# A change to a kernel

A Trainium2 kernel in raw Bass. Each change is traced through the code before it is run; then its result is given, and at the end why.

## The inputs

The reference program's inputs, by name, type and shape:

~~~text
x: float32 [3125, 256]
src: int32 [100000]
dst: int32 [100000]
edge_attr_3: float32 [100000, 3]
edge_attr_4: float32 [100000, 4]
edge_attr_8: float32 [100000, 8]
edge_weight: float32 [100000]
L0_gnn_W6: float32 [256, 256]
L0_gnn_b6: float32 [256]
L0_gnn_W7: float32 [256, 256]
L0_gnn_b7: float32 [256]
L0_gnn_Wp: float32 [256, 256]
L0_gnn_bp: float32 [256]
L1_gnn_w1_s: float32 [64, 64]
L1_gnn_w1_v: float32 [64, 64]
L1_gnn_wsc_s: float32 [64, 64]
L1_gnn_wsc_v: float32 [64, 64]
L1_gnn_w2_s: float32 [128, 64]
L1_gnn_w2_v: float32 [128, 64]
L1_gnn_fc_w1: float32 [8, 64]
L1_gnn_fc_w2: float32 [64, 64]
L1_gnn_fc_w3: float32 [64, 256]
L1_gnn_g_s: float32 [64]
L1_gnn_g_v: float32 [64]
L2_gnn_W: float32 [256, 256]
L2_gnn_a_src: float32 [8, 32]
L2_gnn_a_dst: float32 [8, 32]
L2_gnn_edge_W: float32 [256, 3]
L2_gnn_edge_b: float32 [256]
L2_gnn_bias: float32 [256]
L3_gnn_W: float32 [256, 256]
L3_gnn_b: float32 [256]
~~~

## The kernel

This version passes the check below. Parts that the changes do not touch are left out, as marked.

~~~python
from contextlib import ExitStack
import numpy as np
import concourse.bass as bass
from concourse import mybir
F32, I32, BF16 = mybir.dt.float32, mybir.dt.int32, mybir.dt.bfloat16
ALU, ACT, AX = mybir.AluOpType, mybir.ActivationFunctionType, mybir.AxisListType
def up(n, m):
    return -(-n // m) * m
P = 128
N, E, D = 3125, 100000, 256
NB = -(-N // P)
NPAD = NB * P
LAST = N - (NB - 1) * P
BJ = 16
EJ = up(-(-E // P), BJ)
EF = E - (P - 1) * EJ
PADS = EJ - EF
H, HD = 8, 32
MUL = 64
NCD = up((E + (P - 1) * NB) // P, 8)
GS = 2
NUS = up((E + (GS * P - 1) * NB) // (GS * P), 16)
NCS = NUS * GS
RD, RS = 8, 16
# ... lines 25 to 27 left out
TW = D + H
# ... lines 29 to 34 left out
    def n(self, k):
        return self.base + k
# ... lines 37 to 41 left out
    def s(self, c, ring):
        return self.sems[c % ring]
    def n(self, c, ring):
        return self.base[c % ring] + 16 * (c // ring + 1)
# ... lines 46 to 50 left out
        self.eng, self.regs, self.row, self.top, self.first = eng, regs, row, top, None
# ... lines 52 to 56 left out
def program(nc, t, out):
    with ExitStack() as ctx:
        v, a, pe, g, sp = nc.vector, nc.scalar, nc.tensor, nc.gpsimd, nc.sync
# ... lines 60 to 70 left out
        def dram(name, shape, dt=F32):
# ... lines 72 to 74 left out
        ps = [ctx.enter_context(nc.psum_tensor(f"bank{i}", [P, 512], F32))[:, :] for i in range(8)]
        rec_d_dram, rec_s_dram = dram("rec_d", (P * NCD + PADS, RD)), dram("rec_s", (P * NCS + PADS, RS))
# ... lines 77 to 82 left out
        din_dram = dram("din_dram", (NB, P))
# ... lines 84 to 87 left out
        ident, iota = sb("ident", P), sb("iota", P)
        lane = sb("lane", 1)
        rec_d = sb("rec_d_sb", NCD * RD)
        big = sb("big", NCS * RS)
        acc = sb("acc", 2 * NCD * H)
# ... lines 93 to 95 left out
        deg_d, deg_s = sb("deg_d", 2 * NB), sb("deg_s", 2 * NB)
# ... lines 97 to 104 left out
        def cut(buf, at, n, *dims):
            r = buf[:, at:at + n]
            if len(dims) == 2:
                r = r.rearrange("p (a b) -> p a b", a=dims[0])
            if len(dims) == 3:
                r = r.rearrange("p (a b c) -> p a b c", a=dims[0], b=dims[1])
            return r
# ... lines 112 to 119 left out
        def by_rank(table):
            rows_in = table.shape[0] - PADS
            return table[0:rows_in].rearrange("(p c) r -> p (c r)", p=P)
        v_step, a_step = signal("vector_step"), signal("scalar_step")
        def then_v(ins):
            ins.then_inc(v_step.s, 1)
            v_step.over(1)
            v.wait_ge(v_step.s, v_step.n(0))
        def drained(ins):
            v.drain()
# ... lines 130 to 134 left out
        def meet():
            for eng in (v, a, pe, g):
                eng.drain().then_inc(met.s, 1)
# ... lines 138 to 159 left out
        scattered_s, scattered_d, deg_kept = signal("scattered_s"), signal("scattered_d"), signal("degrees_kept")
        src_i = idx_s[:, 0:EJ]
        at = [0]
# ... lines 163 to 200 left out
        sums = ring[:, o:o + BJ * NB]
        picked_rows = sums.rearrange("p (j k) -> p j k", j=BJ)
        o += BJ * NB
        earlier = ring[:, o:o + 4 * BJ]
# ... lines 205 to 225 left out
        ones, before = small[:, 0:P], small[:, P:2 * P]
# ... lines 227 to 239 left out
        DIN = 9600
        def prepare_pool():
# ... lines 242 to 248 left out
            g.memset(pad_s.rearrange("p (c r) -> p c r", r=RS)[:, :, S_SL], -1.0).then_inc(made.s, 1)
# ... lines 250 to 276 left out
        def load_lanes(buf, name, j0, nj, landed):
            for p0, part in lane_rows(name, j0, nj):
                sp.dma_start(buf[p0:p0 + part.shape[0], 0:part.shape[1]], part).then_inc(landed.s, 16)
        def prepare_sync():
# ... lines 281 to 287 left out
            sp.dma_start(rec_s_dram[0:P * NCS].rearrange("(p n c) r -> p n (c r)", p=P, n=RS),
                         rows(pad_s, RS, NCS)).then_inc(prefilled.s, 16)
# ... lines 290 to 298 left out
            sp.dma_start(key_dram[6 * P:EJ], turned_key[0:EJ - 6 * P, 6 * P:7 * P]).then_inc(key_out.s, 16)
            sp.wait_ge(key_out.s, 32)
            for b in range(NBATCH):
                if b >= 2:
                    sp.wait_ge(bcast_used.s, bcast_used.n(b - 1))
                sp.dma_start(bcast[b % 2].rearrange("p j e -> p (j e)"),
                             key_dram[b * BJ:(b + 1) * BJ].rearrange("(o j) p -> o (j p)", o=1)
                             .to_broadcast([P, BJ * P])).then_inc(bcast_in.s(b, 2), 16)
# ... lines 307 to 312 left out
        def prepare_scalar():
# ... lines 314 to 316 left out
            for part in range(QUARTERS):
                js = slice(part * EH, (part + 1) * EH)
                landed += 16 * 3 * (3 if part * EH < EF else 2)
                a.wait_ge(attrs_in.s, landed)
                a.copy(stage_s[:, js, S_SH:S_SH + 4], ea4_raw).then_inc(attrs_staged.s, 1)
                a.copy(stage_s[:, js, S_EA:S_EA + 8], ea8_raw).then_inc(attrs_staged.s, 1)
                a.copy(stage_d[:, js, D_EA:D_EA + 3], ea3_raw).then_inc(attrs_staged.s, 1)
                a.copy(stage_d[:, js, D_W], w_raw[:, js]).then_inc(attrs_staged.s, 1)
            for b in range(NBATCH):
                a.wait_ge(step_done.s, step_done.n(b + 1))
                a.copy(snap[b % 2].rearrange("p j k -> p (j k)"), ps[2 + b % 2][:, 0:(BJ + 1) * NB]
                       ).then_inc(prefix_kept.s, 1)
                for half in range(2):
                    ins = a.copy(lane_hot[b % 2][half].rearrange("p j e -> p (j e)"), hot_bank[half])
# ... lines 331 to 356 left out
        def rank_tensor(b):
# ... lines 358 to 363 left out
            pe.matmul(bank[:, 0:nk * NB].rearrange("p (j k) -> p j k", j=nk), ident, rows(carry, nk, NB),
# ... lines 365 to 371 left out
            for half in range(2):
                for q in range(HT):
                    ins = pe.transpose(hot_bank[half][:, q * P:(q + 1) * P], hot_lo[b % 2][:, half * HT + q, :],
# ... lines 375 to 384 left out
        def prepare_tensor():
# ... lines 386 to 388 left out
            for q in range(7):
                width = min(P, EJ - q * P)
                ins = pe.transpose(key_bank[q // 4][0:width, (q % 4) * P:(q % 4 + 1) * P],
                                   key_f[:, q * P:q * P + width], ident)
# ... lines 393 to 422 left out
        def block_starts_vector():
# ... lines 424 to 426 left out
            drained(v.tensor_scalar(base, firsts, float(GS * P), None, ALU.mult))
        def block_places_vector(b):
            js = slice(b * BJ, (b + 1) * BJ)
# ... lines 430 to 436 left out
            table_rows(0, js, b, NCS)
        def count_vector(k, b):
            js, hi = slice(b * BJ, (b + 1) * BJ), hot_hi[2 + k]
            v.tensor_tensor(cnt_lo[b % 2][k], rows(iota_p, BJ, P), lanes(key_lo[k][:, js], BJ, P), ALU.is_equal)
            drained(v.tensor_tensor(hi, rows(iota_p[:, 0:NB], BJ, NB), lanes(key_hi[k][:, js], BJ, NB), ALU.is_equal))
            v.tensor_tensor(cnt_w[b % 2][k], hi.rearrange("p j (o k) -> p j o k", o=1).to_broadcast([P, BJ, 4, NB]),
                            w_part[:, :, js].rearrange("p s (j o) -> p j s o", o=1).to_broadcast([P, BJ, 4, NB]),
# ... lines 444 to 448 left out
        def unit_starts(unit, counted_edges, ends):
            drained(v.tensor_scalar(units_i, counted_edges, float(unit - 1), None, ALU.add))
            drained(v.tensor_scalar(units_i, units_i, unit.bit_length() - 1, None, ALU.logical_shift_right))
            drained(v.tensor_copy(units, units_i))
            drained(v.tensor_tensor_scan(ends, units, zeros.to_broadcast([P, NB]), 0.0, ALU.add, ALU.add))
            drained(v.tensor_tensor(firsts, ends, units, ALU.subtract))
        def start_vector():
            drained(v.tensor_copy(nodes, deg_d_first[:, NB:2 * NB]))
            v.drain().then_inc(totals.s, 1)
            v.wait_ge(offsets_in.s, 1)
            unit_starts(P, ps[0][:, 5 * NB:6 * NB], ends_d)
            drained(v.tensor_scalar(start, firsts, float(P), None, ALU.mult))
            v.tensor_tensor(start, start, ps[0][:, 4 * NB:5 * NB], ALU.add).then_inc(start_ready.s, 1)
        def rank_vector(b):
            js = slice(b * BJ, (b + 1) * BJ)
# ... lines 464 to 475 left out
        def rows_vector(b):
            v.drain()
# ... lines 478 to 482 left out
            table_rows(1, slice(b * BJ, (b + 1) * BJ), b, NCD)
        def table_rows(k, js, b, chunks):
# ... lines 485 to 490 left out
            if padded < BJ:
                n = BJ - padded
                drained(v.tensor_scalar(place[:, 0:n], iota[:, 0:n], float(P * chunks + b * BJ + padded - EF), pad_lane,
                                       ALU.add, ALU.mult))
                drained(v.tensor_tensor(place_hi[:, padded:BJ], place_hi[:, padded:BJ], place[:, 0:n], ALU.add))
            v.scalar_tensor_tensor(out=row_of[k][:, js], in0=place_lo, scalar=float(chunks), in1=place_hi,
                                   op0=ALU.mult, op1=ALU.add).then_inc(rows_ready.s, 1)
        def bucket_numbers(nb, j, number, ends, out_i):
# ... lines 499 to 501 left out
            return v.tensor_scalar(out_i[:, 0:j], bucket_of[:, 0:j], float(nb - 1), None, ALU.min)
        def count_fields_vector():
# ... lines 504 to 517 left out
            v.drain().then_inc(fields_staged.s, 1)
        def prepare_vector():
            for buf in (src_i, dst_i):
                v.memset(buf[:, EF:EJ], 4095)
            v.memset(w_raw[:, EF:EJ], 0.0)
            v.drain().then_inc(consts.s, 1)
# ... lines 524 to 529 left out
            v.tensor_scalar(ident, iota, lane[:, 0:1], None, ALU.is_equal)
            v.tensor_scalar(before, iota, lane[:, 0:1], None, ALU.is_gt)
            v.tensor_scalar(at_or_behind, iota, lane[:, 0:1], -1.0, ALU.is_le, ALU.mult)
            v.tensor_scalar(pad_lane, lane, float(P - 1), None, ALU.is_equal)
# ... lines 534 to 536 left out
            v.drain().then_inc(consts.s, 1)
# ... lines 538 to 543 left out
            v.drain().then_inc(consts.s, 1)
# ... lines 545 to 548 left out
            v.drain().then_inc(fields_staged.s, 1)
            block_starts_vector()
            v.wait_ge(key_turned.s, 1)
            for q in range(7):
                width = min(P, EJ - q * P)
# ... lines 554 to 567 left out
                        count_vector(k, b - 2)
            v.wait_ge(counted_used.s, 2)
            degrees_vector(0, deg_s)
            degrees_vector(1, deg_d_first)
            start_vector()
            for b in range(NBATCH + 3):
                if b < NBATCH:
                    rank_vector(b)
                if b >= 3:
                    rows_vector(b - 3)
            v.wait_ge(number_made.s, 2)
            bucket_numbers(NB, JS, number_s, ends_s, bucket_i).then_inc(numbers_ready.s, 1)
            v.drain()
            bucket_numbers(NB, JD, number_d, ends_d, block_i).then_inc(numbers_ready.s, 1)
# ... lines 582 to 588 stand in the diff
        o += 2 * P
        h1 = cut(acc, o, 2 * 512, 2, 512)
# ... lines 591 to 605 stand in the diff
        rec_turned, rec_kept = signal("rec_turned"), signal("rec_kept")
        first_done, first_act = signal("first_done"), signal("first_act")
        second_done, second_act = signal("second_done"), signal("second_act")
        third_done, w_kept = signal("third_done"), signal("w_kept")
# ... lines 610 to 626 stand in the diff
                             t["L1_gnn_fc_w1"]).then_inc(fc_in.s, 16)
            for k in range(2):
                sp.dma_start(fc2[k * MUL:(k + 1) * MUL, k * MUL:(k + 1) * MUL],
                             t["L1_gnn_fc_w2"]).then_inc(fc_in.s, 16)
# ... lines 631 to 636 stand in the diff
                        sp.wait_ge(rec_turned.s, n - 2)
                        sp.wait_ge(w_kept.s, 8 * (n - 2))
                    sp.dma_start(rec_b[:, n % 3, :], by_rank(rec_s_dram)[:, n * P:(n + 1) * P]
                                 ).then_inc(rec_b_in.s(n, 3), 16)
                i = n - 2
                if i >= 0:
# ... lines 643 to 711 stand in the diff
                    i = c // 8
# ... lines 713 to 719 stand in the diff
                    a.wait_ge(third_done.s, c + 1)
                    if k == 0:
# ... lines 722 to 741 stand in the diff
        table_out, col_turned, col_kept = signal("table_out"), signal("col_turned"), signal("col_kept")
        col_product, col_ended = signal("col_product"), signal("col_ended")
        var_ready, root_ready = signal("var_ready"), signal("root_ready")
        table_ready, weights_in = signal("table_ready"), signal("weights_in")
        stats = ring[:, 5000:5000 + NB * 6].rearrange("p (b s) -> p b s", s=6)
        mv = ring[:, 5200:5200 + NB * 2].rearrange("p (b s) -> p b s", s=2)
        rstd = ring[:, 5300:5300 + NB]
        def root_scalar(buf):
            a.wait_ge(var_ready.s, var_ready.n(1))
            a.activation(buf, buf, ACT.Sqrt).then_inc(root_ready.s, 1)
            var_ready.over(1)
        def reciprocal_of_root(buf):
            v.wait_ge(root_ready.s, root_ready.n(1))
# ... lines 755 to 769 left out
        def write_table(table, view):
            sp.wait_ge(table_ready.s, table_ready.n(1))
            sp.dma_start(table.rearrange("(b p) k -> p b k", p=P), view).then_inc(table_out.s, 16)
            table_ready.over(1)
            table_out.over(16)
# ... lines 775 to 778 left out
        def linear_tensor(view, weight, width=D):
            for n in range(NB + 2):
                if n < NB:
                    if n >= 4:
                        pe.wait_ge(col_kept.s, col_kept.n(n - 3))
                    for k in range(2):
                        ins = pe.transpose(ps[n % 4][:, k * P:(k + 1) * P], view[:, n, k * P:(k + 1) * P], ident)
# ... lines 786 to 795 left out
        def linear_keep(b):
# ... lines 797 to 799 left out
            a.copy(turned[:, b % 4, :], ps[b % 4][:, 0:D]).then_inc(col_kept.s, 1)
# ... lines 801 to 813 left out
        x_zeroed, x_in, rec_in = signal("x_zeroed"), signal("x_in"), signal("rec_in")
        hot_made, din_picked, normed = signal("hot_made"), signal("din_picked"), signal("normed")
        norm_squared, norm_rooted = signal("norm_squared"), signal("norm_rooted")
        weighed, summed, added = signal("weighed"), signal("summed"), signal("added")
# ... lines 818 to 821 left out
        staged = cut(big, 0, NB * TW, NB, TW)
        acc0 = cut(acc, 0, NB * D, NB, D)
        xg = cut(big, NB * TW, RG * TW, RG, TW)
        onehot = cut(acc, NB * D, 16 * P, 16, P)
# ... lines 826 to 829 left out
        row_parts = [acc[:, NB * D + k * 3 * NT * P // 2:NB * D + (k + 1) * 3 * NT * P // 2].bitcast(BF16)
# ... lines 831 to 837 left out
        def rows_tensor():
            pe.wait_ge(rec_in.s, 16)
            for f, where in enumerate(row_fields):
                for g_i in range(NT):
                    c0 = last_chunk(g_i)
                    ins = pe.transpose(ps[2 * f + g_i // 4][:, g_i % 4 * P:(g_i % 4 + 1) * P],
                                       recd3[:, c0:c0 + P, where], ident)
                ins.then_inc(rows_turned.s, 1)
        def rows_vector_parts():
            for f in range(4):
# ... lines 848 to 862 left out
                v.drain().then_inc(rows_split.s, 1)
# ... lines 864 to 874 left out
        def first_sync():
# ... lines 876 to 881 left out
            sp.dma_start(rec_d, by_rank(rec_d_dram)).then_inc(rec_in.s, 16)
# ... lines 883 to 888 left out
        def first_pool():
            g.wait_ge(table_out.s, table_out.n(0))
            g.wait_ge(rec_in.s, 16)
            for c in range(NCD):
                if c >= RG and c % 2 == 0:
                    g.wait_ge(summed.s, summed.n((c - RG) // 2 + 1))
# ... lines 895 to 898 left out
        def first_vector():
# ... lines 900 to 905 left out
            v.wait_ge(rec_in.s, 16)
            rows_vector_parts()
            v.wait_ge(din_in.s, 16)
            blk1, blk2 = Numbers(v, regs_v, blk_d_row, NB - 1), Numbers(v, regs_v2, blk_d_row, NB - 1)
            for n in range(NCD + 24):
# ... lines 911 to 918 left out
                if 0 <= c < NCD:
# ... lines 920 to 924 left out
                    ins = v.tensor_tensor(picked[:, c % 8, :], dst_hot[i % 4][:, c % 8, :],
                                          acc[:, bass.ds(blk2.at(c) * P + DIN, P)], ALU.mult)
# ... lines 927 to 944 left out
                if c >= 0:
                    if c % 2 == 0:
                        v.wait_ge(summed.s, summed.n(c // 2 + 1))
                    if c >= 1:
                        v.wait_ge(added.s, added.n(c))
                    here = acc[:, bass.ds(blk1.at(c) * D, D)]
                    v.tensor_tensor(here, here, half_bank(c), ALU.add).then_inc(added.s, 1)
        def first_scalar():
            for n in range(NCD + 12):
# ... lines 954 to 960 left out
                if c >= 0:
# ... lines 962 to 965 left out
                    if c >= 16 and c % 2 == 0:
                        a.wait_ge(summed.s, summed.n(c // 2 - 7))
                    ins = a.mul(onehot[:, c % 16, :], dst_hot[c // 8 % 4][:, c % 8, :], norm[:, c:c + 1])
                    if c % 2 == 1:
                        ins.then_inc(weighed.s, 1)
        def half_bank(c):
            return ps[c // 2 % 8][:, c % 2 * D:c % 2 * D + D]
        def first_tensor():
            rows_tensor()
            pe.wait_ge(rows_split.s, 4)
            for c in range(NCD):
                pe.wait_ge(gathered.s(c, RG), gathered.n(c, RG))
                if c % 2 == 0:
                    pe.wait_ge(weighed.s, weighed.n(c // 2 + 1))
                    if c >= 16:
                        pe.wait_ge(added.s, added.n(c - 14))
                pe.matmul(half_bank(c), onehot[:, c % 16, :], xg[:, c % RG, 0:D], start=True, stop=True)
                if c % 2 == 1:
                    pe.drain().then_inc(summed.s, 1)
        first_sync()
        first_pool()
        first_vector()
        first_scalar()
        first_tensor()
        gathered.over(NCD, RG)
        weighed.over(NCD // 2)
# ... lines 992 to 1006 stand in the diff
        hg = cut(ring, 0, R2 * D, R2, D)
        hot20 = cut(acc, NB * D, 20 * P, 20, P)
        def gather_pool(slot, table, index, count, ring_len):
            g.wait_ge(table_out.s, table_out.n(0))
            for c in range(count):
                if c >= ring_len and c % 2 == 0:
                    g.wait_ge(summed.s, summed.n((c - ring_len) // 2 + 1))
                g.indirect_dma_start(
                    out=slot[:, c % ring_len, :], out_offset=None, in_=table,
                    in_offset=bass.IndirectOffsetOnAxis(ap=index(c), axis=0)).then_inc(gathered.s(c, ring_len), 16)
# ... lines 1017 to 1023 stand in the diff
                    ins = v.tensor_scalar(hot20[:, n % 20, :], iota, recd3[:, n, D_DL:D_DL + 1], norm[:, n:n + 1],
# ... lines 1025 to 1059 stand in the diff
            load(wsc[:, MUL:2 * MUL], t["L1_gnn_wsc_v"])
            load(w2[:, 0:MUL], t["L1_gnn_w2_s"])
# ... lines 1062 to 1071 stand in the diff
        added.over(NCD // 2)
        meet()
        h7 = acc0
        linear_tensor(acc0, w7)
        linear_scalar()
        then_v(relu_bias_vector(h7, b7))
        linear_over()
        meet()
        def residual_vector():
            for b in range(NB):
                v.wait_ge(col_product.s, col_product.n(b + 1))
                v.tensor_tensor(x3[:, b, :], x3[:, b, :], ps[4 + b % 4][:, 0:D], ALU.add).then_inc(col_ended.s, 1)
                v.wait_ge(col_ended.s, col_ended.n(b + 1))
                ins = v.tensor_tensor(x3[:, b, :], x3[:, b, :], bp, ALU.add)
# ... lines 1086 to 1093 left out
        acc1 = cut(acc, 0, NB * 512, NB, 512)
        turned1 = cut(ring, 0, 1024, 2, 512)
        neg_sl = norm[:, 0:NCS]
        keys_kept = signal("keys_kept")
        def vector_parts(bank, b):
            for q in range(4):
                part = x3[:, b, 0:MUL] if q == 0 else x3[:, b, MUL + q - 1:4 * MUL:3]
                ins = pe.transpose(bank[0:MUL, q * P:(q + 1) * P], part, ident)
# ... lines 1102 to 1123 left out
        def y_scalar():
            for b in range(NB):
# ... lines 1126 to 1128 left out
                a.copy(turned1[0:MUL, b % 2, :], ps[b % 2][0:MUL, :]).then_inc(col_kept.s, 1)
        def y_vector():
            v.wait_ge(rec_in.s, 32)
# ... lines 1132 to 1141 left out
            v.drain().then_inc(table_ready.s, 1)
# ... lines 1143 to 1148 left out
        v.wait_ge(table_out.s, table_out.n(0))
# ... lines 1150 to 1160 left out
        assert o <= ring.shape[1]
# ... lines 1162 to 1169 left out
        wq_in = again(fc_in, 16 * 18)
        def third_sync():
# ... lines 1172 to 1178 left out
            for c in range(NCS):
# ... lines 1180 to 1187 left out
        def third_pool():
            for n in range(NCS + 6):
                if n < NCS:
# ... lines 1191 to 1200 left out
        def third_scalar():
            a.wait_ge(keys_kept.s, 1)
            for n in range(NCS + 7):
                c = n - 7
                if c >= 0:
# ... lines 1206 to 1209 left out
                    for d in range(3):
                        ins = a.mul(dots[:, c % 2, d * MUL:(d + 1) * MUL], vectors[:, d * MUL:(d + 1) * MUL],
# ... lines 1212 to 1214 left out
                if 0 <= c < NCS:
                    i, hot = c // 4, oh1[c // 4 % 2]
                    if c % 4 == 0 and i >= 2:
                        a.wait_ge(summed.s, summed.n(4 * i - 4))
                    ins = a.activation(hot[:, c % 4, :], iota, ACT.Abs, bias=neg_sl[:, c:c + 1])
                    if c % 4 == 3:
                        then_a(ins)
                        a.activation(hot, hot, ACT.Relu, bias=1.0, scale=-1.0).then_inc(hot_made.s, 1)
        def third_vector():
            then_v(v.memset(acc, 0.0))
            blk = Numbers(v, regs_v, blk_s_row, NB - 1)
            for n in range(NCS + 3):
                c = n
                if c < NCS:
# ... lines 1229 to 1234 left out
                    if c >= 2:
                        v.wait_ge(summed.s, summed.n(c - 1))
# ... lines 1237 to 1245 left out
                if c >= 0 and c % GS == GS - 1:
                    u = c // GS
                    v.wait_ge(summed.s, summed.n(c + 1))
                    if u >= 1:
                        v.wait_ge(added.s, added.n(u))
                    here = acc[:, bass.ds(blk.at(u) * 512, 512)]
                    v.tensor_tensor(here, here, ps[6 + u % 2], ALU.add).then_inc(added.s, 1)
        def third_tensor():
            for c in range(NCS):
# ... lines 1255 to 1261 left out
                if c % GS == 0 and u >= 2:
                    pe.wait_ge(added.s, added.n(u - 1))
                pe.matmul(ps[6 + u % 2], oh1[c // 4 % 2][:, c % 4, :], mid[:, c % 2, 0:512],
                          start=(c % GS == 0), stop=(c % GS == GS - 1)).then_inc(summed.s, 1)
# ... lines 1266 to 1271 left out
        gathered.over(NCS, RY)
        w_rows_in.over(NCS, W1)
        summed.over(NCS)
        added.over(NUS)
        hot_made.over(NCS // 4)
        meet()
        o1 = cut(big, 0, NB * D, NB, D)
# ... lines 1279 to 1282 left out
        def output_tensor():
            for n in range(NB + 1):
                if n < NB:
                    if n >= 2:
                        pe.wait_ge(col_kept.s, col_kept.n(n - 1))
                    for q in range(4):
                        at1 = 3 * P if q == 0 else (q - 1) * P
                        pe.transpose(ps[4 * (n % 2)][:, q * P:(q + 1) * P], acc1[:, n, at1:at1 + P], ident)
# ... lines 1291 to 1300 left out
        def output_scalar():
            root_scalar(dn)
            for n in range(NB + 2):
                if n < NB:
# ... lines 1305 to 1307 left out
                    a.copy(turned_a[:, n % 2, :], ps[4 * (n % 2)])
                    a.copy(turned_x[0:MUL, n % 2, :], ps[4 * (n % 2) + 1][0:MUL, :]).then_inc(col_kept.s, 1)
# ... lines 1310 to 1320 left out
        def output_vector():
            v.tensor_scalar(dn, deg_s[:, NB:2 * NB], 1.0, None, ALU.max).then_inc(var_ready.s, 1)
            reciprocal_of_root(dn)
            then_v(v.tensor_scalar(dn, dn, float(1.0 / np.sqrt(2.0 * MUL)), None, ALU.mult))
# ... lines 1325 to 1353 left out
        alpha, amax = cut(acc, 0, NCD * H, NCD, H), cut(acc, NCD * H, NCD * H, NCD, H)
        source = cut(acc, 0, NB * TW, NB, TW)
        big_b = big.bitcast(BF16)
# ... lines 1357 to 1360 left out
        hmask, cmask, h_of = big[:, o:o + H], big[:, o + H:o + H + 16], big[:, o + 24:o + 24 + P]
        o += 24 + P
        amat = cut(big, o + 4, 32, 2, 16)
        first_lane, last_lane, ones_row = (big[:, o + 36 + k:o + 37 + k] for k in range(3))
        assert o + 39 <= big.shape[1]
        wexp = wts[:, 1280:1280 + P].bitcast(BF16)
        step = wts[:, 1408:1408 + P]
# ... lines 1368 to 1412 left out
        def attention_scalar():
            for n in range(NB + 3):
# ... lines 1415 to 1417 left out
                if b >= 0:
                    a.wait_ge(col_product.s, col_product.n(b + 1))
                    a.copy(source[:, b, :], ps[4 + b % 4][:, 0:TW])
                    a.copy(heads[:, b, 0, :], ps[4 + b % 4][:, H:LW2]).then_inc(source_kept.s, 1)
            a.drain().then_inc(table_ready.s, 1)
            a.wait_ge(ends_spread.s, ends_spread.n(1))
            for k, buf in enumerate((first_bc, last_bc)):
                for half in range(2):
                    a.copy(buf[:, half * CH:(half + 1) * CH], ps[2 * k + half][:, 0:CH]).then_inc(ends_kept.s, 1)
        def attention_vector():
# ... lines 1428 to 1433 left out
            v.drain().then_inc(ends_flags.s, 1)
# ... lines 1435 to 1441 left out
            v.drain().then_inc(amat_made.s, 1)
# ... lines 1443 to 1447 left out
            v.drain().then_inc(att_kept.s, 1)
# ... lines 1449 to 1468 left out
        def attention_constants_vector():
# ... lines 1470 to 1472 left out
            v.drain()
            for edges in ea_t:
                ins = v.tensor_scalar(edges, edges, ones_row, None, ALU.add)
            v.drain().then_inc(edges_cleared.s, 1)
# ... lines 1477 to 1495 left out
            v.drain().then_inc(consts_made.s, 1)
# ... lines 1497 to 1507 left out
        both = cut(ring, o, 2 * P, 2, P)
# ... lines 1509 to 1533 left out
        v.wait_ge(table_out.s, table_out.n(0))
# ... lines 1535 to 1566 left out
        def logits_tensor():
            blk = Numbers(pe, regs_t, blk_d_row, NB - 1)
            pe.wait_ge(consts_made.s, consts_made.n(1))
            for n in range(NCD + 24):
# ... lines 1571 to 1596 left out
                for i in range(NBT):
                    end = min(16 * i + 15, NCD - 1)
                    parts = in_batch(i) * H
                    if n == end + 4:
# ... lines 1601 to 1603 left out
                        pe.transpose(ps[5][0:parts, 0:P], alpha[:, 16 * i:16 * i + parts // H, :]
                                     .rearrange("p c h -> p (c h)"), ident).then_inc(logits_turned.s, 1)
# ... lines 1606 to 1613 left out
        def logits_scalar():
            a.wait_ge(consts_made.s, consts_made.n(1))
            for n in range(NCD + 16):
# ... lines 1617 to 1622 left out
                for i in range(NBT):
# ... lines 1624 to 1631 left out
                    if n == min(16 * i + 6, NCD + 1):
# ... lines 1633 to 1635 left out
                        a.copy(turns[0:parts, i % 2, 0:P], ps[6][0:parts, 0:P]).then_inc(turns_kept.s, 1)
# ... lines 1637 to 1649 left out
        def logits_vector():
# ... lines 1651 to 1657 left out
            for n in range(NCD + 16):
# ... lines 1659 to 1671 left out
                if 0 <= c < NCD:
                    v.drain()
                    v.tensor_reduce(reds[:, c % 32, :], prod3[:, c % 3, :].rearrange("p (h d) -> p h d", h=H), AX.X,
                                    ALU.add)
                for i in range(NBT):
                    end = min(16 * i + 15, NCD - 1)
                    parts = in_batch(i) * H
                    if n == end + 2:
                        here = alpha[:, 16 * i:end + 1, :]
                        r0 = 16 * (i % 2)
                        v.drain()
# ... lines 1683 to 1685 left out
                    if n == end + 8:
                        v.wait_ge(logits_turned.s, logits_turned.n(i + 1))
                        v.wait_ge(turns_kept.s, turns_kept.n(i + 1))
                        if i >= 1:
                            v.drain()
                        v.tensor_tensor_scan(forth[0:parts, :], turns[0:parts, i % 2, 0:P], ps[5][0:parts, 0:P], -BIG,
                                             ALU.add, ALU.max).then_inc(maxed.s, 1)
                        v.drain()
# ... lines 1694 to 1732 left out
        def weighted_rows(eng, c):
            eng.wait_ge(exps.s, exps.n(c // 4 + 1))
            eng.wait_ge(spill.s(c, RB), spill.n(c, RB))
            if c >= 8:
                eng.wait_ge(summed.s, summed.n(c - 7))
# ... lines 1738 to 1743 left out
        def sums_scalar():
            a.copy(ident_b3, ident)
            a.copy(away_b[:, 0, :], off_first).then_inc(aways_made.s, 1)
            for n in range(NCD + 6):
                if n < NCD and n % 4 == 0:
                    i, hot = n // 4, oh3[n // 4 % OH3]
                    if i >= OH3:
                        a.wait_ge(summed.s, summed.n(4 * (i - OH3) + 4))
# ... lines 1752 to 1754 left out
                    a.activation(hot, hot, ACT.Relu, bias=1.0, scale=-1.0).then_inc(hot_made.s, 1)
                c = n - 6
                if c >= 0 and c % 4 == 3:
                    i = c // 4
                    a.wait_ge(lowered.s, lowered.n(1 if 4 * i + 4 <= CH else 2))
                    if i >= 2:
                        a.wait_ge(summed.s, summed.n(4 * i - 4))
# ... lines 1762 to 1766 left out
        def sums_tensor():
# ... lines 1768 to 1771 left out
            for k in range(4 * H):
                half, h, reach = k // (2 * H), k // 2 % H, (fwd, bwd)[k % 2]
# ... lines 1774 to 1776 left out
                pe.matmul(ps[k % 8][:, 0:CH], lanes(ident[0:H, h:h + 1], 1, P)[:, 0, :],
                          reach[:, half * CH:(half + 1) * CH], start=False, stop=True).then_inc(carry_spread.s, 1)
            pe.wait_ge(carry_used.s, carry_used.n(4 * H))
            pe.wait_ge(accs_zeroed.s, accs_zeroed.n(1))
            for c in range(NCD):
                pe.wait_ge(hot_made.s, hot_made.n(c // 4 + 1))
                pe.wait_ge(msgs_v.s, msgs_v.n(c + 1))
                if c >= 8:
                    pe.wait_ge(added.s, added.n(c - 7))
                pe.matmul(ps[c % 8][:, 0:TW], oh3[c // 4 % OH3][:, c % 4, :], msg[:, c % 8, :],
                          start=True, stop=True).then_inc(summed.s, 1)
        def carry_vector():
# ... lines 1789 to 1794 left out
            v.drain().then_inc(carried.s, 1)
            k = 0
            for half in range(2):
                cs = slice(half * CH, (half + 1) * CH)
                for h in range(H):
                    for _ in range(2):
# ... lines 1801 to 1803 left out
                        v.drain()
                        k += 1
                v.tensor_tensor(alpha[:, cs, :], alpha[:, cs, :], amax[:, cs, :], ALU.subtract).then_inc(lowered.s, 1)
        def sums_vector():
            blk = Numbers(v, regs_v, blk_d_row, NB - 1)
            v.wait_ge(accs_zeroed.s, accs_zeroed.n(1))
            for n in range(NCD + 4):
# ... lines 1811 to 1814 left out
                if c >= 0:
                    v.wait_ge(summed.s, summed.n(c + 1))
                    if c >= 1:
                        v.wait_ge(added.s, added.n(c))
                    here = big[:, bass.ds(blk.at(c) * TW, TW)]
                    v.tensor_tensor(here, here, ps[c % 8][:, 0:TW], ALU.add).then_inc(added.s, 1)
            v.wait_ge(added.s, added.n(NCD))
# ... lines 1822 to 1853 left out
        def scaled_vector():
            v.tensor_scalar(dinv, deg_d[:, NB:2 * NB], 1.0, None, ALU.add).then_inc(var_ready.s, 1)
# ... lines 1856 to 1864 left out
        def fourth_vector():
            blk = Numbers(v, regs_v, blk_s_row, NB - 1)
            for n in range(NCS + 16):
                if n < NCS:
                    if n >= 20 and n % 2 == 0:
                        v.wait_ge(summed.s, summed.n(n // 2 - 9))
# ... lines 1871 to 1874 left out
                if u >= 0 and n % 2 == 1:
                    v.wait_ge(summed.s, summed.n(u + 1))
                    if u >= 1:
                        v.drain()
                    here = acc[:, bass.ds(blk.at(u) * D, D)]
                    v.tensor_tensor(here, here, ps[u % 8][:, 0:D], ALU.add).then_inc(added.s, 1)
        def fourth_tensor():
            for c in range(NCS):
                u = c // 2
                pe.wait_ge(gathered.s(c, R4), gathered.n(c, R4))
                if c % 2 == 0:
                    pe.wait_ge(hot_made.s, hot_made.n(u + 1))
                    if u >= 8:
                        pe.wait_ge(added.s, added.n(u - 7))
                pe.matmul(ps[u % 8][:, 0:D], oh20[:, c % 20, :], sg[:, c % R4, :],
                          start=(c % 2 == 0), stop=(c % 2 == 1))
                if c % 2 == 1:
                    pe.drain().then_inc(summed.s, 1)
        def end_vector():
            v.wait_ge(added.s, added.n(NUS))
# ... lines 1895 to 1900 left out
            v.drain().then_inc(table_ready.s, 1)
# ... lines 1902 to 1917 left out
        v.wait_ge(table_out.s, table_out.n(0))
# ... lines 1919 to 1947 left out
~~~

## The check

Each version is built for the chip and then run in the instruction-level simulator with its race detector on. The run must end, and the outputs must be finite and agree with the reference within bounds. A version can fail by a data race, a semaphore race, a deadlock, NaN or inf, wrong values, a read of memory that it has not written, or a refusal by the build. The simulator fills memory that was never written with NaN and refuses most reads of bytes that still belong to an earlier tile. The race detector takes semaphore waits and drains, with what follows from them, as order. Queue order serves between TensorE's matmuls and transposes, except in the row-tile case below; on another engine it does not order a compute instruction's write after an earlier compute instruction's read, whatever the distance. It also counts as data races, when nothing orders them, two engines on one PSUM bank and 32-partition quadrant, reads included; two matmuls from different row tiles of one tiling mode into one bank and quadrant; and two Pool instructions in which different Q7 cores both read or both write the same 16 partitions, the cores being counted from each operand's start partition. A wait on an engine's compute instruction covers its earlier compute instructions. Most reads of SBUF or PSUM bytes last written under another tensor's name are refused, padding included.

## Change 1, to the kernel above

~~~diff
--- before.py
+++ after.py
@@ -582,7 +582,9 @@
             v.drain()
             v.tensor_copy(deg_d, deg_d_first)
             v.drain().then_inc(deg_kept.s, 1)
-        o = 0
+        RW = 16
+        w_out = cut(big, 0, RW * D, RW, D)
+        o = NB * D + 20 * P
         rec_b = cut(acc, o, 3 * P, 3, P)
         o += 3 * P
         rec_t = cut(acc, o, 2 * P, 2, P)
@@ -591,15 +593,14 @@
         o += 2 * 512
         h2 = cut(acc, o, 2 * 512, 2, 512)
         o += 2 * 512
-        RW = 16
-        w_out = cut(acc, o, RW * D, RW, D)
-        o += RW * D
         fc1 = cut(acc, o, 512, 4, P)
         o += 512
         fc2, fc3 = acc[:, o:o + P], acc[:, o + P:o + P + D]
         o += P + D
-        assert o <= DIN
+        assert o <= acc.shape[1]
         fc_all = acc[:, o - 512 - P - D:o]
+        turned_bank, first_bank, second_bank = ps[7][:, 0:P], ps[4], ps[5]
+        third_bank = (ps[6][:, 0:D], ps[6][:, D:2 * D], ps[7][:, D:2 * D])
         din_t, din_row = ring[0:NB, 5200:5200 + P], acc[:, DIN:DIN + NPAD]
         fc_zeroed, fc_in, fc_scaled = signal("fc_zeroed"), signal("fc_in"), signal("fc_scaled")
         rec_b_in, w_stored = slots("rec_b_in", 3), slots("w_stored", 2)
@@ -610,17 +611,20 @@
         din_turned, din_ready = signal("din_turned"), signal("din_ready")
         din_out, din_in = signal("din_out"), signal("din_in")
         NG = NCS // 8
-        def mlp_vector():
-            v.wait_ge(scattered_s.s, 16 * EJ)
-            v.memset(fc_all, 0.0).then_inc(fc_zeroed.s, 1)
-            v.wait_ge(fc_in.s, 16 * 18)
-            then_v(v.tensor_scalar(fc3, fc3, 0.125, None, ALU.mult))
-            v.tensor_scalar(fc3[:, 2 * MUL:3 * MUL], fc3[:, 2 * MUL:3 * MUL], 0.5773502691896258, None,
-                            ALU.mult).then_inc(fc_scaled.s, 1)
+        def din_vector():
             v.wait_ge(din_turned.s, 1)
             v.tensor_copy(din_t, ps[4][0:NB, 0:P]).then_inc(din_ready.s, 1)
-        def mlp_sync():
+        def din_sync():
             sp.wait_ge(scattered_s.s, 16 * EJ)
+            sp.wait_ge(din_ready.s, 1)
+            sp.dma_start(din_dram, din_t).then_inc(din_out.s, 16)
+            sp.wait_ge(din_out.s, 16)
+            sp.dma_start(din_row, din_dram.rearrange("(o b) p -> o (b p)", o=1).to_broadcast([P, NPAD])
+                         ).then_inc(din_in.s, 16)
+        def din_tensor():
+            pe.wait_ge(deg_kept.s, 1)
+            pe.transpose(ps[4][0:NB, 0:P], deg_d[:, 0:NB], ident).then_inc(din_turned.s, 1)
+        def mlp_weights_sync():
             sp.wait_ge(fc_zeroed.s, 1)
             for k in range(8):
                 sp.dma_start(fc1[k * RS + S_EA:k * RS + S_EA + 8, k // 2, (k % 2) * MUL:(k % 2) * MUL + MUL],
@@ -631,6 +635,12 @@
                 for to, part in enumerate((2, 0, 3, 1)):
                     sp.dma_start(fc3[k * MUL:(k + 1) * MUL, to * MUL:(to + 1) * MUL],
                                  t["L1_gnn_fc_w3"][:, part * MUL:(part + 1) * MUL]).then_inc(fc_in.s, 16)
+        def mlp_weights_vector():
+            v.wait_ge(fc_in.s, 16 * 18)
+            then_v(v.tensor_scalar(fc3, fc3, 0.125, None, ALU.mult))
+            v.tensor_scalar(fc3[:, 2 * MUL:3 * MUL], fc3[:, 2 * MUL:3 * MUL], 0.5773502691896258, None,
+                            ALU.mult).then_inc(fc_scaled.s, 1)
+        def mlp_sync():
             for n in range(NG + 2):
                 if n < NG:
                     if n >= 3:
@@ -643,69 +653,58 @@
                     sp.wait_ge(w_kept.s, 8 * (i + 1))
                     sp.dma_start(weights_dram[8 * i:8 * i + 8].rearrange("c p k -> p c k"),
                                  w_out[:, 8 * (i % 2):8 * (i % 2) + 8, :]).then_inc(w_stored.s(i, 2), 16)
-            sp.wait_ge(din_ready.s, 1)
-            sp.dma_start(din_dram, din_t).then_inc(din_out.s, 16)
-            sp.wait_ge(din_out.s, 16)
-            sp.dma_start(din_row, din_dram.rearrange("(o b) p -> o (b p)", o=1).to_broadcast([P, NPAD])
-                         ).then_inc(din_in.s, 16)
-        def mlp_tensor():
-            pe.wait_ge(deg_kept.s, 1)
-            pe.wait_ge(fc_scaled.s, 1)
-            for n in range(8 * NG + 14):
-                i = n // 8
-                c = n - 5
-                if c >= 0 and c % 8 == 0 and c // 8 < NG:
-                    i = c // 8
-                    pe.wait_ge(rec_b_in.s(i, 3), rec_b_in.n(i, 3))
-                    if i >= 1:
-                        pe.wait_ge(rec_kept.s, i)
-                    pe.transpose(ps[0][:, 0:P], rec_b[:, i % 3, :], ident).then_inc(rec_turned.s, 1)
-                c = n - 7
-                if c >= 0 and c % 8 == 0 and c // 8 < NG:
-                    i = c // 8
-                    pe.wait_ge(rec_kept.s, i + 1)
-                    if i >= 1:
-                        pe.wait_ge(first_act.s, i)
-                    for j in range(4):
-                        ins = pe.matmul(ps[1][:, j * P:(j + 1) * P], fc1[:, j, :], rec_t[:, i % 2, :],
-                                        start=True, stop=True)
-                    ins.then_inc(first_done.s, 1)
-                c = n - 10
-                if c >= 0 and c % 8 == 0 and c // 8 < NG:
-                    i = c // 8
-                    pe.wait_ge(first_act.s, i + 1)
-                    if i >= 1:
-                        pe.wait_ge(second_act.s, i)
-                    pe.matmul(ps[4], fc2, h1[:, i % 2, :], start=True, stop=True).then_inc(second_done.s, 1)
-                c = n - 14
-                if 0 <= c < NCS:
-                    i, k = c // 8, c % 8
-                    half = slice((k % 2) * MUL, (k % 2) * MUL + MUL)
-                    if k == 0:
-                        pe.wait_ge(second_act.s, i + 1)
-                    if c >= 3:
-                        pe.wait_ge(w_kept.s, c - 2)
-                    pe.matmul(ps[5 + c % 3][:, 0:D], h2[half, i % 2, (k // 2) * P:(k // 2) * P + P],
-                              fc3[half, :], start=True, stop=True).then_inc(third_done.s, 1)
-            pe.wait_ge(deg_kept.s, 1)
-            pe.wait_ge(second_act.s, NG)
-            pe.transpose(ps[4][0:NB, 0:P], deg_d[:, 0:NB], ident).then_inc(din_turned.s, 1)
+        MLP_STEPS = 8 * NG + 14
+        def mlp_tensor_step(n):
+            c = n - 5
+            if c >= 0 and c % 8 == 0 and c // 8 < NG:
+                i = c // 8
+                pe.wait_ge(rec_b_in.s(i, 3), rec_b_in.n(i, 3))
+                if i >= 1:
+                    pe.wait_ge(rec_kept.s, i)
+                pe.transpose(turned_bank, rec_b[:, i % 3, :], ident).then_inc(rec_turned.s, 1)
+            c = n - 7
+            if c >= 0 and c % 8 == 0 and c // 8 < NG:
+                i = c // 8
+                pe.wait_ge(rec_kept.s, i + 1)
+                if i >= 1:
+                    pe.wait_ge(first_act.s, i)
+                for j in range(4):
+                    ins = pe.matmul(first_bank[:, j * P:(j + 1) * P], fc1[:, j, :], rec_t[:, i % 2, :],
+                                    start=True, stop=True)
+                ins.then_inc(first_done.s, 1)
+            c = n - 10
+            if c >= 0 and c % 8 == 0 and c // 8 < NG:
+                i = c // 8
+                pe.wait_ge(first_act.s, i + 1)
+                if i >= 1:
+                    pe.wait_ge(second_act.s, i)
+                pe.matmul(second_bank, fc2, h1[:, i % 2, :], start=True, stop=True).then_inc(second_done.s, 1)
+            c = n - 14
+            if 0 <= c < NCS:
+                i, k = c // 8, c % 8
+                half = slice((k % 2) * MUL, (k % 2) * MUL + MUL)
+                if k == 0:
+                    pe.wait_ge(second_act.s, i + 1)
+                if c >= 3:
+                    pe.wait_ge(w_kept.s, c - 2)
+                pe.matmul(third_bank[c % 3], h2[half, i % 2, (k // 2) * P:(k // 2) * P + P],
+                          fc3[half, :], start=True, stop=True).then_inc(third_done.s, 1)
         def mlp_scalar():
-            for n in range(8 * NG + 14):
+            for n in range(MLP_STEPS):
                 c = n - 5
                 if c >= 0 and c % 8 == 0 and c // 8 < NG:
                     i = c // 8
                     a.wait_ge(rec_turned.s, i + 1)
                     if i >= 2:
                         a.wait_ge(first_done.s, i - 1)
-                    a.copy(rec_t[:, i % 2, :], ps[0][:, 0:P]).then_inc(rec_kept.s, 1)
+                    a.copy(rec_t[:, i % 2, :], turned_bank).then_inc(rec_kept.s, 1)
                 c = n - 7
                 if c >= 0 and c % 8 == 0 and c // 8 < NG:
                     i = c // 8
                     a.wait_ge(first_done.s, i + 1)
                     if i >= 2:
                         a.wait_ge(second_done.s, i - 1)
-                    a.activation(h1[:, i % 2, :], ps[1], ACT.Silu, scale=float(1.0 / np.sqrt(8.0))
+                    a.activation(h1[:, i % 2, :], first_bank, ACT.Silu, scale=float(1.0 / np.sqrt(8.0))
                                  ).then_inc(first_act.s, 1)
                 c = n - 10
                 if c >= 0 and c % 8 == 0 and c // 8 < NG:
@@ -713,7 +712,7 @@
                     a.wait_ge(second_done.s, i + 1)
                     if i >= 2:
                         a.wait_ge(third_done.s, 8 * (i - 1))
-                    a.activation(h2[:, i % 2, :], ps[4], ACT.Silu, scale=0.125).then_inc(second_act.s, 1)
+                    a.activation(h2[:, i % 2, :], second_bank, ACT.Silu, scale=0.125).then_inc(second_act.s, 1)
                 c = n - 14
                 if 0 <= c < NCS:
                     i, k = c // 8, c % 8
@@ -722,20 +721,18 @@
                         a.wait_ge(rec_b_in.s(i, 3), rec_b_in.n(i, 3))
                         if i >= 2:
                             a.wait_ge(w_stored.s(i, 2), w_stored.n(i, 2) - 16)
-                    a.mul(w_out[:, c % RW, 0:2 * MUL], ps[5 + c % 3][:, 0:2 * MUL],
+                    a.mul(w_out[:, c % RW, 0:2 * MUL], third_bank[c % 3][:, 0:2 * MUL],
                           rec_b[:, i % 3, k * RS + S_SH:k * RS + S_SH + 1])
-                    a.copy(w_out[:, c % RW, 2 * MUL:D], ps[5 + c % 3][:, 2 * MUL:D]).then_inc(w_kept.s, 1)
+                    a.copy(w_out[:, c % RW, 2 * MUL:D], third_bank[c % 3][:, 2 * MUL:D]).then_inc(w_kept.s, 1)
         prepare_pool()
         prepare_sync()
         prepare_scalar()
         prepare_tensor()
         prepare_vector()
-        mlp_vector()
-        mlp_sync()
-        mlp_tensor()
-        mlp_scalar()
-        v.wait_ge(w_stored.s(NG - 2, 2), w_stored.n(NG - 2, 2))
-        v.wait_ge(w_stored.s(NG - 1, 2), w_stored.n(NG - 1, 2))
+        din_vector()
+        din_sync()
+        din_tensor()
+        v.wait_ge(scattered_s.s, 16 * EJ)
         v.wait_ge(scattered_d.s, 16 * EJ)
         v.wait_ge(numbers_in.s, 32)
         meet()
@@ -992,15 +989,18 @@
         summed.over(NCD // 2)
         added.over(NCD)
         meet()
-        h6 = cut(big, 0, NB * D, NB, D)
+        h6 = cut(big, RW * D, NB * D, NB, D)
         def h6_vector():
             v.wait_ge(weights_in.s, weights_in.n(0))
             relu_bias_vector(h6, b6).then_inc(table_ready.s, 1)
         pe.wait_ge(weights_in.s, weights_in.n(0))
         linear_tensor(acc0, w6)
         linear_scalar()
+        v.memset(fc_all, 0.0).then_inc(fc_zeroed.s, 1)
+        mlp_weights_sync()
         h6_vector()
         linear_over()
+        mlp_weights_vector()
         write_table(h6_table, h6)
         meet()
         R2 = 22
@@ -1017,7 +1017,7 @@
         def second_vector():
             then_v(v.memset(acc0, 0.0))
             blk = Numbers(v, regs_v, blk_d_row, NB - 1)
-            for n in range(NCD + 16):
+            for n in range(NCD + 8):
                 if n < NCD:
                     if n >= 20 and n % 2 == 0:
                         v.wait_ge(summed.s, summed.n(n // 2 - 9))
@@ -1025,35 +1025,40 @@
                                           ALU.is_equal, ALU.mult)
                     if n % 2 == 1:
                         ins.then_inc(weighed.s, 1)
-                c = n - 16
+                c = n - 8
                 if c >= 0:
                     if c % 2 == 0:
                         v.wait_ge(summed.s, summed.n(c // 2 + 1))
                     if c >= 1:
                         v.drain()
                     here = acc[:, bass.ds(blk.at(c) * D, D)]
-                    ins = v.tensor_tensor(here, here, half_bank(c), ALU.add)
+                    ins = v.tensor_tensor(here, here, quarter_bank(c), ALU.add)
                     if c % 2 == 1:
                         ins.then_inc(added.s, 1)
+        def quarter_bank(c):
+            return ps[c // 2 % 4][:, c % 2 * D:c % 2 * D + D]
         def second_tensor():
+            pe.wait_ge(fc_scaled.s, 1)
+            step = 0
             for c in range(NCD):
+                while step * NCD < (c + 1) * MLP_STEPS:
+                    mlp_tensor_step(step)
+                    step += 1
                 p = c // 2
                 pe.wait_ge(gathered.s(c, R2), gathered.n(c, R2))
                 if c % 2 == 0:
                     pe.wait_ge(weighed.s, weighed.n(p + 1))
-                    if p >= 8:
-                        pe.wait_ge(added.s, added.n(p - 7))
-                pe.matmul(half_bank(c), hot20[:, c % 20, :], hg[:, c % R2, :], start=True, stop=True)
+                    if p >= 4:
+                        pe.wait_ge(added.s, added.n(p - 3))
+                ins = pe.matmul(quarter_bank(c), hot20[:, c % 20, :], hg[:, c % R2, :], start=True, stop=True)
                 if c % 2 == 1:
-                    pe.drain().then_inc(summed.s, 1)
+                    ins.then_inc(summed.s, 1)
         recs3 = cut(big, 0, NCS * RS, NCS, RS)
         w1 = wts[0:MUL, 0:2 * MUL]
         wsc = wts[0:MUL, 128:128 + 2 * MUL]
         w2 = wts[:, 256:256 + 2 * MUL]
         gain_s, gain_v = wts[:, 384:384 + MUL], wts[:, 448:448 + MUL]
         def second_sync():
-            sp.wait_ge(table_out.s, table_out.n(0))
-            sp.dma_start(big[:, 0:NCS * RS], by_rank(rec_s_dram)).then_inc(rec_in.s, 16)
             load(w1[:, 0:MUL], t["L1_gnn_w1_s"])
             load(w1[:, MUL:2 * MUL], t["L1_gnn_w1_v"])
             load(wsc[:, 0:MUL], t["L1_gnn_wsc_s"])
@@ -1062,10 +1067,16 @@
             load(w2[:, MUL:2 * MUL], t["L1_gnn_w2_v"])
             load(gain_s, everywhere("L1_gnn_g_s", MUL))
             load(gain_v, everywhere("L1_gnn_g_v", MUL))
+            mlp_sync()
+            sp.wait_ge(table_out.s, table_out.n(0))
+            sp.wait_ge(w_stored.s(NG - 2, 2), w_stored.n(NG - 2, 2))
+            sp.wait_ge(w_stored.s(NG - 1, 2), w_stored.n(NG - 1, 2))
+            sp.dma_start(big[:, 0:NCS * RS], by_rank(rec_s_dram)).then_inc(rec_in.s, 16)
         second_sync()
         gather_pool(hg, h6_table, lambda c: recd3i[:, c, D_IDX:D_IDX + 1], NCD, R2)
         second_vector()
         second_tensor()
+        mlp_scalar()
         gathered.over(NCD, R2)
         weighed.over(NCD // 2)
         summed.over(NCD // 2)
~~~

### Trace

1. The diff in order.
 - Layout: `w_out` moves from `acc` to `big[0:RW*D]`. `rec_b`, `rec_t`, `h1`, `h2`, `fc1`, `fc2` and `fc3` start at `o = NB * D + 20 * P` in `acc`. New names are `turned_bank` (ps[7] columns 0–127), `first_bank` ps[4], `second_bank` ps[5], and `third_bank` (ps[6] low half, ps[6] high half, ps[7] high half).
 - `mlp_vector`, `mlp_sync` and `mlp_tensor` are split into din, weights and MLP parts. The tensor part becomes `mlp_tensor_step(n)`.
 - `mlp_scalar` takes the new banks.
 - The call list runs only the din part at the start; v waits for `scattered_s` there and no longer for `w_stored`.
 - `h6` moves to `big[RW*D:]`; the `fc_all` memset and the weight loads run during the linear step.
 - `second_vector` lags by 8 instead of 16 and uses `quarter_bank` (ps[0..3]). `second_tensor` interleaves MLP steps, and `summed` moves from a drain to the matmul.
 - `second_sync` runs `mlp_sync`, then waits, then loads `big`. `mlp_scalar` is called in the second pass.

2. Sizes. NB = 25, EJ = 784, NCD = 808, NUS = 416, NCS = 832, NG = 104, MLP_STEPS = 846. `acc` has 2·808·8 = 12928 columns. `o` runs 8960, then 9344 after `rec_b`, 9600 after `rec_t`, 10624, 11648, 12160 after `fc1` and 12544 after `fc2`/`fc3`. The assert holds. `hot20` covers 6400–8959, so it ends where `rec_b` begins. `fc_all` is 11648–12543 and overlaps `din_row` (9600–12799), which `first_vector` reads before the preceding `meet()`. No overlap in time.

3. `big` has 832·16 = 13312 columns. `w_out` is 0–4095 and `h6` is 4096–10495, disjoint. Could the reload of `big[:, 0:NCS * RS]` overwrite either too early? SP first waits for `table_out` (the DMA that reads `h6`) and both final `w_stored` slots. For NG = 104 those are batches 102 and 103, one per slot, and each full count means the data of that slot's stores has been read. Closed by these waits.

4. Weights. v's memset raises `fc_zeroed`; SP waits for it. DMAs: 8 for `fc1`, 2 for `fc2`, 2·4 for `fc3`, 18 in all, which agrees with `v.wait_ge(fc_in.s, 16 * 18)`. The first scaling goes through `then_v`, the second raises `fc_scaled`, and PE starts with `pe.wait_ge(fc_scaled.s, 1)`. Every byte is written under these names before the first matmul.

5. din path. PE waits for `deg_kept`, transposes into ps[4], v copies to `din_t`, and SP waits for `scattered_s` and `din_ready` before writing `din_dram` and, after `din_out`, `din_row`. `din_vector` no longer waits for `scattered_s` before writing `ring`. Which preparation buffers lie at ring columns 5200–5327, and who last reads them, stands in omitted lines, so nothing is concluded there. The new `v.wait_ge(scattered_s.s, 16 * EJ)` precedes the meet.

6. Do the interleaved steps all run? `while step * NCD < (c + 1) * MLP_STEPS`: at c = 0, steps 0 and 1 run (808 < 846, 1616 is not). At c = 807 the bound is 808·846, so the last step is 845. That agrees with `range(MLP_STEPS)` on ACT.

7. Deadlock between PE and SP? SP at n = 3 needs `rec_turned` 1 and `w_kept` 8, then loads batch 3. PE transposes batch 3 at step 29, after thirds 0–14 (steps 14–28), so batch 0's eight are already issued and ACT can finish them. SP stores batch 0 at n = 2, which ACT's batch 2 needs through `w_stored`. No cycle. In the second pass, PE at c = 8 (p = 4) needs `added` 1 and `weighed` 5. v gives `weighed` 5 at n = 9 and, in the same trip, adds c = 1, which needs only `summed` 1. No cycle.

8. `summed` on the matmul: the Trainium skill's PSUM page says matmuls start and complete in program order and that an increment attached to the engine instruction fires on completion, so the odd matmul covers the even one. v reads `quarter_bank(c)` only after that, and PE reuses the bank after `added` p − 3. At p = 4 that is `added` 1, the adds of c = 0 and c = 1 in bank 0. ps[0..3] is closed.

9. Now the MLP banks. PE writes `third_bank[c % 3]` and ACT reads it in `a.mul(...)` and `a.copy(...)`, the latter raising `w_kept`. PE's guard is `if c >= 3: pe.wait_ge(w_kept.s, c - 2)`, which protects reuse of the same third only. Before, the thirds were ps[5], ps[6] and ps[7], one bank each. Now thirds 0 and 1 share ps[6]: does anything order ACT's read of third 0 against PE's write of third 1?

10. By hand. Step 14 (third c = 0) runs when (c_main + 1)·846 exceeds 14·808 = 11312, so c_main = 13. PE waits for `second_act` 1 and writes ps[6][:, 0:256], raising `third_done` to 1. ACT may then read that half. PE goes on to main matmul 13 (wait `gathered`), and at c_main = 14 runs step 15, third c = 1: k = 1 so no `second_act` wait, and c < 3 so no `w_kept` wait. It writes ps[6][:, 256:512]. Between the two, PE's waits are `gathered` (Pool's DMA), `weighed` (v) and, for p ≥ 4, `added` (v). v and Pool wait on `summed` there; none of these follows from ACT's read of third 0. All 128 partitions are touched by both engines, so every quadrant is shared.

11. A middle trip: c = 33 in ps[6] low, c = 34 in ps[6] high. PE at 34 waits for `w_kept` 32, which covers thirds 0–31, not third 33, which ACT may be reading. Again unordered. The same PSUM page states that a TensorE write with a ScalarE read in one bank and quadrant collides even at disjoint columns.

12. ps[7] too: `turned_bank` (columns 0–127) is written by transposes and read by ACT into `rec_t`, while `third_bank[2]` (columns 256–511) is read by ACT in other trips. At step 21, PE first needs only `w_kept` 5 for third 7; the step-21 transpose of batch 2 waits for `rec_kept` 2 and `rec_b_in` 2, neither covering ACT's read of third 5 in ps[7]. A second conflict of the same kind.

13. Forecast. Space, weights, the din chain as printed, `big` reuse and loop counts close. The `ps[6]` sharing leaves PE's write of third 1 beside ACT's read of third 0 with no wait between them, in every batch, with a like conflict in `ps[7]`. The lack of order does not depend on a schedule, and no deadlock or build refusal comes ahead of it. The race detector should report a PSUM bank conflict.

Verdict before the run: it fails with a data race (chance of passing: 4 in 100).

### Result

The version failed with a data race.

~~~text
PsumBankConflict: PSUM bank conflict (core 0): PE WRITE(bank6) and the earlier PE WRITE(bank6) both use PSUM bank 6, partitions 0-31, and nothing orders them: the earlier instruction is PE instruction #5083 and engine PE is only synchronized with PE instructions through #5081. PSUM collision: two Tensor Engine matmuls from different row tiles (stationary operands at SBUF partitions 0 and 64, tiling mode 64x128) write the same PSUM bank quadrant (partitions 0-127 and 0-127) without ordering. The PE array runs different row tiles of one tiling mode concurrently; on trn2 this is NRT error 1004 (PSUM_COLLISION) at 4 or more fp32 columns per matmul and silently wrong sums at 1-2 columns.
Prior Instruction I-54847 :  PE Matmult wait:S[second_act]>=1 out=[dt.float32@bank6_set:[[512, 128], [1, 256]]] in=[dt.float32@acc_set+12288:[[12928, 64], [1, 256]], dt.float32@acc_set+10624:[[12928, 64], [1, 128]]] start_tensor_calc=True stop_tensor_calc=True tile_size=(64, 128) tile_position=(0, 0)  update:S[third_done]++1
Current Instruction I-54856 :  PE Matmult out=[dt.float32@bank6_set+256:[[512, 128], [1, 256]]] in=[dt.float32@acc_set+839680:[[12928, 64], [1, 256]], dt.float32@acc_set+838016:[[12928, 64], [1, 128]]] start_tensor_calc=True stop_tensor_calc=True tile_size=(64, 128) tile_position=(64, 0)  update:S[third_done]++1
~~~

## Trying a fix

The message names two PE writes, I-54847 and I-54856, in bank 6. Step 9 finds the shared ps[6] and step 10 the absent wait, but both look at ACT's reads. These are thirds 0 and 1: `half` starts at partitions 0 and 64, so the row tiles differ and queue order does not serve. The line that sets it off is `third_bank = (ps[6][:, 0:D], ps[6][:, D:2 * D], ps[7][:, D:2 * D])`. A repair must keep the row tiles apart, or order them by a wait or an explicit drain, and also order PE against ACT, in ps[7] too. The main pass keeps ps[0..3], so two whole banks can serve the thirds by `c % 2`, which is also the row tile. The transpose then shares ps[4] with the first layer: `rec_kept` already guards one direction, and `first_act` the other.

~~~diff
--- before.py
+++ after.py
@@ -600,6 +600,6 @@
         assert o <= acc.shape[1]
         fc_all = acc[:, o - 512 - P - D:o]
-        turned_bank, first_bank, second_bank = ps[7][:, 0:P], ps[4], ps[5]
-        third_bank = (ps[6][:, 0:D], ps[6][:, D:2 * D], ps[7][:, D:2 * D])
+        turned_bank, first_bank, second_bank = ps[4][:, 0:P], ps[4], ps[5]
+        third_bank = (ps[6][:, 0:D], ps[7][:, 0:D])
         din_t, din_row = ring[0:NB, 5200:5200 + P], acc[:, DIN:DIN + NPAD]
         fc_zeroed, fc_in, fc_scaled = signal("fc_zeroed"), signal("fc_in"), signal("fc_scaled")
@@ -662,4 +662,5 @@
                 if i >= 1:
                     pe.wait_ge(rec_kept.s, i)
+                    pe.wait_ge(first_act.s, i)
                 pe.transpose(turned_bank, rec_b[:, i % 3, :], ident).then_inc(rec_turned.s, 1)
             c = n - 7
@@ -686,7 +687,7 @@
                 if k == 0:
                     pe.wait_ge(second_act.s, i + 1)
-                if c >= 3:
-                    pe.wait_ge(w_kept.s, c - 2)
-                pe.matmul(third_bank[c % 3], h2[half, i % 2, (k // 2) * P:(k // 2) * P + P],
+                if c >= 2:
+                    pe.wait_ge(w_kept.s, c - 1)
+                pe.matmul(third_bank[c % 2], h2[half, i % 2, (k // 2) * P:(k // 2) * P + P],
                           fc3[half, :], start=True, stop=True).then_inc(third_done.s, 1)
         def mlp_scalar():
@@ -722,7 +723,7 @@
                         if i >= 2:
                             a.wait_ge(w_stored.s(i, 2), w_stored.n(i, 2) - 16)
-                    a.mul(w_out[:, c % RW, 0:2 * MUL], third_bank[c % 3][:, 0:2 * MUL],
+                    a.mul(w_out[:, c % RW, 0:2 * MUL], third_bank[c % 2][:, 0:2 * MUL],
                           rec_b[:, i % 3, k * RS + S_SH:k * RS + S_SH + 1])
-                    a.copy(w_out[:, c % RW, 2 * MUL:D], third_bank[c % 3][:, 2 * MUL:D]).then_inc(w_kept.s, 1)
+                    a.copy(w_out[:, c % RW, 2 * MUL:D], third_bank[c % 2][:, 2 * MUL:D]).then_inc(w_kept.s, 1)
         prepare_pool()
         prepare_sync()
~~~

Even thirds stay in ps[6] and odd ones in ps[7], each waiting for `w_kept` c - 1, which covers third c - 2. In ps[4], `first_act` i precedes transpose i and `rec_kept` i + 1 precedes first layer i. The new waits name ACT work from trips 8i - 1 and c + 12, before PE's steps 8i + 5 and c + 14, so no cycle arises. The remaining risk is a fault after this point, in omitted buffers or in the later hand-over. Chance of passing: 82 in 100.

The patched version passed the check.

The run confirms the two-bank layout and its waits together; no hunk was run alone, and the patched version was not run on a chip. The patch cures the fault and keeps the interleaving. It gives up overlap: a third's bank is reused after two thirds instead of three. The previous batch's first and second layers already wait for these counts, so the transpose's `rec_kept` and `first_act` waits and the first layer's own `first_act` wait are redundant.

## Why change 1 failed

The deciding rule is that queue order does not hold between matmuls from different row tiles of one tiling mode in one bank and quadrant, even at disjoint columns. The check states it, and the Trainium skill's PSUM page agrees. Before the change, consecutive thirds had separate banks, `ps[5 + c % 3]`, and reuse three thirds later waited on `w_kept`, hence on the earlier matmul.

On a chip. A chip could be harmed: the page measured error 1004 at four or more fp32 columns, and these write 256 (not run on a chip; main matmul 13 and batch 1's first layer are issued between the reported two).

The trace in hindsight. The verdict was right, but the conflict it forecast was not the one reported: step 10 found the right halves of `ps[6]` and the right thirds, but paired ACT's read with PE's write and never tested the two matmuls' row tiles. That pair, and step 12's in `ps[7]`, are likely real conflicts too; the patched version has neither.

False: step 10, "Between the two, PE's waits are `gathered` (Pool's DMA), `weighed` (v)": step 15 precedes trip 14's waits and trip 13 is odd, so neither `weighed` nor `added` stands between. What does stand between is `gathered` and, since n - 7 = 8 at step 15, the waits of batch 1's first layer, `rec_kept` 2 and `first_act` 1, which the step left out; both come from ACT trips before third 0 and show nothing about it. Step 12, "PE first needs only `w_kept` 5 for third 7": at step 21 the transpose comes first; `w_kept` 4, from step 20, was the last such wait.

Step 5 left ring reuse to omitted lines; the patched version keeps that code and passes.

To carry over. When matmuls from different row tiles of one tiling mode write one PSUM bank and quadrant, at whatever columns, check that a wait before the later one follows from the earlier one's completion, or that an explicit drain stands between them, because queue order does not hold across row tiles. A wait that merely stands between them is not enough.
